# A change to a kernel

A Trainium2 kernel in raw Bass. Each change is traced through the code before it is run; then its result is given, and at the end why.

## The inputs

From the reference program:

~~~python
kernel_name = 'mk_adaln_d1_jaxref_r4_6c6e47'
_drawn_inputs = setup_inputs
def setup_inputs(seed: int=0):
    np.random.seed(seed)
    _w = jnp.asarray
    def _L0_attn_setup():
        import jax, jax.numpy as jnp
        import numpy as np
        D_MODEL = 256
        N_HEADS = 16
        HEAD_DIM = D_MODEL // N_HEADS
        NEG_INF = jnp.float32(-1e+30)
        def _alibi_causal_mask(S, dtype):
            q = jnp.arange(S)[:, None]
            k = jnp.arange(S)[None, :]
            return jnp.where(k <= q, -(q - k).astype(dtype), NEG_INF)
        key = jax.random.key(seed)
        ks = jax.random.split(key, 5)
        B, S, D = (4, 512, D_MODEL)
        scale = 1.0 / np.sqrt(D)
        x = jax.random.normal(ks[0], (B, S, D), dtype=jnp.float32)
        w_qkv = jax.random.normal(ks[1], (3 * D, D), dtype=jnp.float32) * scale
        b_qkv = jnp.zeros((3 * D,), dtype=jnp.float32)
        w_out = jax.random.normal(ks[2], (D, D), dtype=jnp.float32) * scale
        b_out = jnp.zeros((D,), dtype=jnp.float32)
        return {'x': x, 'w_qkv': w_qkv, 'b_qkv': b_qkv, 'w_out': w_out, 'b_out': b_out}
    _L0_attn_in = _L0_attn_setup()
    def _L0_ffn_setup():
        import jax, jax.numpy as jnp
        import numpy as np
        TOP_P = 0.3
        key = jax.random.key(seed)
        k1, k2, k3, k4 = jax.random.split(key, 4)
        B, S, D, H, E = (4, 1024, 256, 256, 8)
        x = jax.random.normal(k1, (B, S, D), dtype=jnp.float32)
        gate_W = jax.random.normal(k2, (E, D), dtype=jnp.float32) / np.float32(np.sqrt(D))
        expert_W = jax.random.normal(k3, (E, H, D), dtype=jnp.float32) / np.float32(np.sqrt(D))
        out_W = jax.random.normal(k4, (D, H), dtype=jnp.float32) / np.float32(np.sqrt(H))
        return {'x': x, 'gate_W': gate_W, 'expert_W': expert_W, 'out_W': out_W}
    _L0_ffn_in = _L0_ffn_setup()
    _L0_c = _w((lambda *s: np.random.randn(*s).astype(np.float32) * 0.05)(32, 256))
    _L0_wmod = _w((lambda *s: np.random.randn(*s).astype(np.float32) * 0.05)(256, 6 * 256) * 256 ** (-0.5))
    _d = {'L0_attn_x': _L0_attn_in['x'], 'L0_attn_w_qkv': _L0_attn_in['w_qkv'], 'L0_attn_b_qkv': _L0_attn_in['b_qkv'], 'L0_attn_w_out': _L0_attn_in['w_out'], 'L0_attn_b_out': _L0_attn_in['b_out'], 'L0_ffn_gate_W': _L0_ffn_in['gate_W'], 'L0_ffn_expert_W': _L0_ffn_in['expert_W'], 'L0_ffn_out_W': _L0_ffn_in['out_W'], 'L0_c': _L0_c, 'L0_wmod': _L0_wmod}
    _x0 = _d['L0_attn_x']
    _d['L0_attn_x'] = jax.random.normal(jax.random.fold_in(jax.random.key(seed), 1), (32, 512, 256), dtype=_x0.dtype)
    del _x0
    return _d
def setup_inputs(seed=0):
    import zlib
    import numpy as np
    out = dict(_drawn_inputs(seed))
    spreads = {'L0_attn_b_qkv': (0.0, 0.294), 'L0_attn_b_out': (0.0, 0.32)}
    factors = {}
    for name, (base, spread) in spreads.items():
        noise = np.random.default_rng([zlib.crc32(name.encode()), seed]).standard_normal(out[name].shape)
        drawn = base * np.exp(spread * noise) if base else spread * noise
        out[name] = jnp.asarray(drawn.astype(out[name].dtype))
    for name, factor in factors.items():
        out[name] = (out[name] * factor).astype(out[name].dtype)
    return out
~~~

## The kernel

This version passes the check below. Parts that the changes do not touch are left out, as marked.

~~~python
from contextlib import ExitStack
import numpy as np
import concourse.bass as bass
from concourse import mybir
F32 = mybir.dt.float32
F16 = mybir.dt.float16
BF16 = mybir.dt.bfloat16
ALU = mybir.AluOpType
ACT = mybir.ActivationFunctionType
AX = mybir.AxisListType
P = 128
WS = 16.0
FS = 4 * WS * WS
QONE = 64.0
EPS = 1e-5
TOP_P = 0.3
SLOTS = 16
PE_AT = {
    0: [(0, "out", 0, -2), (3, "ta", 0, 1)],
    1: [(0, "out", 1, -2), (3, "mt", 1, 0)],
    2: [(0, "ta", 1, 1), (2, "pv", 3, -1)],
    3: [],
# ... lines 23 to 35 left out
BANK = {("ta", 0): 1, ("ta", 1): 0, ("mt", 1): 1, ("qk", 0): 1, ("qk", 1): 0, ("t2", 0): 1, ("t2", 1): 0,
# ... lines 37 to 39 left out
ACT_AT = {
# ... lines 41 to 56 left out
DVE_AT = {
# ... lines 58 to 70 left out
POOL_AT = {
# ... lines 72 to 77 left out
SP_AT = {
# ... lines 79 to 87 left out
C_LOADS, Q_LOADS, W_LOADS, X_LOADS = 2, 3, 4, 6
SILU, SILU_T, MOD_A, WQKV, FIRST, MOD_B, WO_P, WEIGHTS, GAIN, ROWS = 3, 5, 7, 13, 15, 17, 19, 27, 35, 41
LATE = {("gate", 0): GAIN, ("moe", 0): GAIN + 2, ("moe", 1): GAIN + 4, ("moe", 2): ROWS}
PE_SILU_T, PE_MOD_A, PE_QKV, PE_MOD_B, PE_TURNED, PE_LATE = 1, 2, 2, 6, 7, 7
HALF = 64
PARTS = 48
MX_ROWS = 49
ST_ROWS = 50
STACK_DMAS = 4
NEG = -1e30
def build(nc, x, w_qkv, b_qkv, w_out, b_out, gate_w, expert_w, out_w, cond, wmod,
          ident_d, mask_d, kaug_d, qaug_d, out):
    NB, S, D = x.shape
    H, HD = 16, 16
    QT = S // P
    DC = D // P
    E = gate_w.shape[0]
    HP = H // 2
    assert (S, D, QT, DC) == (512, 256, 4, 2) and E == 8
    ctx = ExitStack()
    with ctx:
        def sb(name, shape, dt):
            return ctx.enter_context(nc.sbuf_tensor(name, shape, dt))
        def sem(name):
            return ctx.enter_context(nc.semaphore(name))
        def dram(name, shape, dt):
            return nc.dram_tensor(name, shape, dt, kind="Internal").ap()
        ps = ctx.enter_context(nc.psum_tensor("ps", [P, 8, 512], F32))
        ST, MX, MISC = 0, 3, 6
        ident = sb("ident", [P, P], F32)
# ... lines 118 to 137 left out
        xa = sb("xa", [P, QT, D], F32)
        xn_a = sb("xn_a", [P, QT, D], F32)
# ... lines 140 to 144 left out
        hf_a = sb("hf_a", [P, DC, S], F32)
        hh_a = sb("hh_a", [P, DC, S], F16)
        hl_a = sb("hl_a", [P, DC, S], F16)
        qk_st = sb("qk_st", [P, 2, 2, S], F16)
        ou = sb("ou", [P, 4, S], F32)
        oc = sb("oc", [P, DC, S], F32)
        zc = sb("zc", [64, P], F32)
        zr = sb("zr", [64, P], F32)
        rz = sb("rz", [P, DC, S], F32)
        om = sb("om", [P, DC, S], F32)
        oh = sb("oh", [P, DC, S], F16)
        ol = sb("ol", [P, DC, S], F16)
        xc = sb("xc", [P, QT, D], F32)
        xg = sb("xg", [P, QT, D], F32)
        ga_bc = sb("ga_bc", [P, 2, D], F32)
        gb_bc = sb("gb_bc", [P, D], F32)
        ot = sb("ot", [P, QT, D], F32)
        x1 = sb("x1", [P, QT, D], F32)
        xn_c = sb("xn_c", [P, QT, D], F32)
        st_c = sb("st_c", [P, QT, 6], F32)
        mv_c = sb("mv_c", [P, QT, 2], F32)
        ve_c = sb("ve_c", [P, QT], F32)
        nm_c = sb("nm_c", [P, QT], F32)
        rs_c = sb("rs_c", [P, QT], F32)
        hf_c = sb("hf_c", [P, DC, S], F32)
        hh_c = sb("hh_c", [P, DC, S], F16)
        hl_c = sb("hl_c", [P, DC, S], F16)
# ... lines 172 to 180 left out
        scl = sb("scl", [P, 2, QT], F32)
        z0 = sb("z0", [P, QT, D], F32)
        zs = sb("zs", [P, QT, D], F32)
        zg = sb("zg", [P, QT, D], F32)
        res = sb("res", [P, QT, D], F32)
# ... lines 186 to 223 left out
        def sm(name):
            if name not in s:
                s[name] = sem(name)
            return s[name]
        for name in ("ld_c", "ld_m", "ld_q", "ld_w", "ld_x", "set_dve", "set_pe", "set_act", "set_ready", "rows_stored", "kaug_loaded",
# ... lines 229 to 235 left out
                     "ol_ready", "out_ready", "ot_ready", "x1_ready", "xc_loaded", "ga_loaded", "xg_ready",
                     "lnc_stats", "lnc_aggr", "lnc_ready", "rsc_ready", "xnc_ready", "gb_loaded",
                     "t2_ready", "hfc_ready", "hhc_ready", "hlc_ready", "gate_ready", "gate_step", "gate_exp",
                     "scl_ready", "moe_ready", "z0_ready", "zs_ready", "zg_ready", "res_ready", "res_stored"):
            sm(name)
        def wait(eng, name, value):
            if value > 0:
                eng.wait_ge(s[name], value)
        READ = {"ta": ("hha_ready", 2), "qk": ("qk_lo", 4), "mt": ("nm_ready", 4), "t2": ("hhc_ready", 2),
                "gate": ("gate_step", 8), "moe": ("zs_ready", 4), "v": ("v_evicted", 2), "out": ("ot_ready", 2),
                "pv": ("ou_ready", 4)}
        def live(b):
            return 0 <= b < NB
        def iterations(eng, one, first=-2):
            for i in range(first, NB + 2):
                one(i)
        early = ("load_a", "bn_a", "ag_a", "norm_a")
        def play(i, t, table, steps, part=None, late={}):
            for place in range(4):
                for at, name, n, off in table.get(t, []):
                    if at == place and live(i + off) and not (name in early and i + off == 0):
                        steps[name](i + off, n)
                    elif at == place and i + off == -2 and (name, n) in late:
                        late[name, n]()
                if part is not None and place < 3:
                    part(i, t, place)
        SIDE = [(t, name, n, off) for t in range(SLOTS) for at, name, n, off in sorted(PE_AT.get(t, []), key=lambda x: x[0])]
        def before(name, n, b):
            at = [k for k, x in enumerate(SIDE) if x[1:3] == (name, n)][0]
            i = b - SIDE[at][3]
            for back in range(1, 3 * len(SIDE)):
                laps, k = divmod(at - back, len(SIDE))
                _, other, m, off = SIDE[k]
                if BANK[other, m] == BANK[name, n] and (live(i + off + laps) or i + off + laps == -2 and (other, m) in LATE):
                    return other, m, i + off + laps
            return None
        def max_at(i, t):
            return (i + 1, t - 8) if t >= 8 else (i, t + 8)
        CHUNK = [[(0, 0, 1), (1, 1, 1), (2, 2, 1), (3, 3, 1)], [(0, 1, 3), (2, 3, 1)], [(1, 2, 2)]]
        PCOL = {0: 4 * P, 1: 8 * P, 2: 7 * P}
        BLOCKS = [4, 4, 2]
        MX_AT = [(0, 5), (11, 1), (7, 1)]
        MOVES = [6, 2, 2]
        ROWS_AT = [[(0, 0, 1, 0), (1, 1, 1, 1), (2, 2, 1, 2), (3, 3, 1, 3)], [(3, 0, 3, 1), (2, 1, 1, 0)],
                   [(1, 0, 1, 0), (2, 0, 1, 1)]]
        def mask_key(u):
            return mk[:, u * P:(u + 1) * P]
        EYE = mk[:, 4 * P:4 * P + 4 * HALF]
        @block.sync
        def _(sp):
# ... lines 286 to 333 left out
            def load_aug(b, g):
                wait(sp, "nm_ready", b * 4 + g + 1)
                sp.dma_start(qs[MX_ROWS::HALF, 2 * g:2 * g + 2, :].rearrange("j a (t q) -> j (a t) q", t=QT),
                             negm[:]).then_inc(s["aug_loaded"], 16)
            def store_ou(b, g):
                wait(sp, "ou_ready", b * 4 + g + 1)
                wait(sp, "oc_loaded", b * 16)
                wait(sp, "zc_loaded", b * 16)
                sp.dma_start(ou_d[P * g:P * (g + 1), :], ou[:, g, :]).then_inc(s["ou_stored"], 16)
            def load_z(b, _):
                wait(sp, "ou_stored", (b + 1) * 64)
                wait(sp, "zr_ready", b)
                sp.dma_start(zc[:], ou_d.rearrange("(h r) (u t) -> h r u t", r=32, u=4)[:, 16]).then_inc(
                    s["zc_loaded"], 16)
            def load_o(b, _):
                wait(sp, "ou_stored", (b + 1) * 64)
                wait(sp, "om_ready", b * 2)
                src = ou_d.rearrange("(h r) t -> r h t", r=32)[0:HD]
                sp.dma_start(oc[:].rearrange("p c t -> p (c t)"), src).then_inc(s["oc_loaded"], 16)
            def store_rz(b, _):
                wait(sp, "zr_ready", b + 1)
                wait(sp, "rz_loaded", b * 16)
                sp.dma_start(rz_d.rearrange("h (u t) -> (h u) t", u=4), zr[:]).then_inc(s["rz_stored"], 16)
            def load_rz(b, _):
                wait(sp, "rz_stored", (b + 1) * 16)
                wait(sp, "om_ready", b * 2)
                src = rz_d.rearrange("(o h) t -> o h t", o=1).broadcast_to([HD, H, S])
                sp.dma_start(rz[:].rearrange("p c t -> p (c t)"), src).then_inc(s["rz_loaded"], 16)
            def load_c(b, _):
                wait(sp, "xg_ready", b)
                sp.dma_start(xc[:], x[b].rearrange("(t p) d -> p t d", p=P)).then_inc(s["xc_loaded"], 16)
            def load_ga(b, _):
                if b == 0:
                    wait(sp, "set_dve", ROWS)
                    sp.dma_start(rows_d, mrow).then_inc(s["rows_stored"], 16)
                wait(sp, "ot_ready", b * 2)
                wait(sp, "rows_stored", 16)
                src = rows_d[b:b + 1, 0:2 * D].rearrange("o (k d) -> o k d", k=2).broadcast_to([P, 2, D])
                sp.dma_start(ga_bc[:], src).then_inc(s["ga_loaded"], 16)
            def load_gb(b, _):
                wait(sp, "zg_ready", b * 2)
                wait(sp, "rows_stored", 16)
                sp.dma_start(gb_bc[:], rows_d[b:b + 1, 2 * D:3 * D].broadcast_to([P, D])).then_inc(
                    s["gb_loaded"], 16)
            def store_res(b, _):
                wait(sp, "res_ready", (b + 1) * 2)
                sp.dma_start(out[b].rearrange("(t p) d -> p t d", p=P), res[:]).then_inc(s["res_stored"], 16)
            steps = dict(load_stack=load_stack, store_ou=store_ou, load_gb=load_gb, load_aug=load_aug, load_c=load_c,
                         store_qk=store_qk, load_a=load_a, load_z=load_z, load_o=load_o, load_ga=load_ga, store_rz=store_rz,
                         load_rz=load_rz, store_res=store_res)
            def one(i):
                for t in range(SLOTS):
                    play(i, t, SP_AT, steps)
            iterations(sp, one)
            wait(sp, "res_stored", NB * 16)
        @block.tensor
        def _(pe):
            mm = nc.tensor.matmul
# ... lines 392 to 426 left out
            def products(dst, pairs):
                for n, (a, b) in enumerate(pairs):
                    x_ = mm(dst, a, b, start=(n == 0), stop=(n == len(pairs) - 1))
                return x_
            def to(name, n, b):
                prev = before(name, n, b)
                if prev is not None:
                    pname, pn, pb = prev
                    if pb == -2:
                        wait(pe, "set_dve", LATE[pname, pn])
                        return ps[:, MISC + BANK[name, n], :]
                    rd, per = READ[pname]
                    wait(pe, rd, pb * per + (2 if pname == "gate" else pn + 1))
                return ps[:, MISC + BANK[name, n], :]
            def gate_rows():
                dst = to("gate", 0, -2)
                pe.wait_ge(s["ld_x"], X_LOADS * 16)
                for n in range(2):
# ... lines 445 to 469 left out
            def t2(b, n):
                dst = to("t2", n, b)
                wait(pe, "xnc_ready", (b + 1) * QT)
                for t in range(QT):
                    x_ = nc.tensor.transpose(dst[:, t * P:(t + 1) * P], xn_c[:, t, n * P:(n + 1) * P], ident[:])
                x_.then_inc(s["t2_ready"], 1)
# ... lines 476 to 504 left out
            def out_(b, n):
                dst = to("out", n, b)
                wait(pe, "ol_ready", (b + 1) * 2)
                for u in range(2):
                    t = slice((2 * n + u) * P, (2 * n + u + 1) * P)
                    pairs = []
                    for c in range(DC):
                        pairs += [(oh[:, c, t], wo_hi[:, c, :]), (oh[:, c, t], wo_lo[:, c, :]),
                                  (ol[:, c, t], wo_hi[:, c, :])]
                    x_ = products(dst[:, u * D:(u + 1) * D], pairs)
                x_.then_inc(s["out_ready"], 1)
            def gate(b, _):
                dst = to("gate", 0, b)
                wait(pe, "hlc_ready", (b + 1) * 2)
                for u in range(QT):
                    t = slice(u * P, (u + 1) * P)
                    pairs = []
                    for c in range(DC):
                        pairs += [(hh_c[:, c, t], gw_hi[:, c, :]), (hh_c[:, c, t], gw_lo[:, c, :]),
                                  (hl_c[:, c, t], gw_hi[:, c, :])]
                    x_ = products(dst[:, u * E:(u + 1) * E], pairs)
                x_.then_inc(s["gate_ready"], 1)
            def moe(b, n):
                if (b, n) == (0, 0):
                    pe.wait_ge(s["set_dve"], ROWS)
                dst = to("moe", n, b)
                wait(pe, "hlc_ready", (b + 1) * 2)
                t = slice(n * P, (n + 1) * P)
                pairs = []
                for c in range(DC):
                    pairs += [(hh_c[:, c, t], moe_hi[:, c, :]), (hh_c[:, c, t], moe_lo[:, c, :]),
                              (hl_c[:, c, t], moe_hi[:, c, :])]
                products(dst, pairs).then_inc(s["moe_ready"], 1)
# ... lines 538 to 600 left out
                if (b, n) == (0, 1):
                    turn_weights()
            steps = dict(ta=ta, t2=t2, qk=qk_first, v=v_, mt=mt, out=out_, gate=gate, moe=moe, pv=weigh)
            def one(i):
                for t in range(SLOTS):
                    if (i, t) == (-1, 8):
                        pe.wait_ge(s["set_dve"], WEIGHTS)
                        pe.wait_ge(s["set_ready"], 2)
                        pe.wait_ge(s["kaug_loaded"], 64)
                    play(i, t, PE_AT, steps, both, late)
            iterations(pe, one)
        @block.scalar
        def _(act):
            act.wait_ge(s["ld_c"], C_LOADS * 16)
            nc.scalar.activation(c_exp, c_nat, ACT.Exp, scale=-1.0).then_inc(s["set_act"], 1)
            act.wait_ge(s["set_ready"], 2)
            act.wait_ge(s["set_dve"], MOD_A)
            def exp(b, h, n):
                if n == 0 and h % 4 == 0:
                    wait(act, "pv_done", b * 4 + h // 4 - 1)
                wait(act, "st_ready", b * 48 + 3 * h + n + 1)
                at, w = [(0, 512), (512, 512), (1024, 256)][n]
                nc.scalar.activation(prob[:, h % 8, at:at + w], ps[:, ST + n, 0:w], ACT.Exp,
                                     scale=1.0 / FS).then_inc(s["exp_done"], 1)
            def turned(name, ready, mod, hf, hh, hf_sem, hh_sem, hl_sem, users):
                def full(b, n):
                    wait(act, ready, b * 2 + n + 1)
                    wait(act, hl_sem, b * 2)
                    nc.scalar.activation(hf[:, n, :], ps[:, MISC + BANK[name, n], :], ACT.Identity,
                                         bias=modT[:, b, mod + 2 + n:mod + 3 + n],
                                         scale=modT[:, b, mod + n:mod + n + 1]).then_inc(s[hf_sem], 1)
                def high(b, n):
                    wait(act, ready, b * 2 + n + 1)
                    for user, per in users:
                        wait(act, user, b * per)
                    nc.scalar.activation(hh[:, n, :], ps[:, MISC + BANK[name, n], :], ACT.Identity,
                                         bias=modT[:, b, mod + 2 + n:mod + 3 + n],
                                         scale=modT[:, b, mod + n:mod + n + 1]).then_inc(s[hh_sem], 1)
                return full, high
            def qk_hi(b, n):
# ... lines 641 to 661 left out
            def z0_(b, n):
                wait(act, "moe_ready", b * 4 + n + 1)
                wait(act, "scl_ready", b + 1)
                wait(act, "zs_ready", b * 4)
                nc.scalar.activation(z0[:, n, :], ps[:, MISC + BANK["moe", n], 0:D], ACT.Copy,
                                     scale=scl[:, 0, n:n + 1]).then_inc(s["z0_ready"], 1)
            def sums_out(b, g):
                wait(act, "pv_done", b * 4 + g + 1)
                if g == 0:
                    wait(act, "ou_stored", b * 64)
                nc.scalar.activation(ou[:, g, :], ps[:, MISC + BANK["pv", g], :], ACT.Copy).then_inc(s["ou_ready"], 1)
            def gate_exp(b, _):
                wait(act, "gate_step", b * 8 + 2)
                wait(act, "gate_step", b * 8)
                nc.scalar.activation(gexp[:], gsub[:], ACT.Exp, scale=1.0 / WS).then_inc(s["gate_exp"], 1)
            def o_hi(b, c):
                wait(act, "om_ready", b * 2 + c + 1)
                wait(act, "out_ready", b * 2)
                wait(act, "ol_ready", b * 2)
                nc.scalar.activation(oh[:, c, :], om[:, c, :], ACT.Copy).then_inc(s["oh_ready"], 1)
            def one(i):
                if i == 0:
                    act.wait_ge(s["set_dve"], WEIGHTS)
                for t in range(SLOTS):
                    play(i, t, ACT_AT, steps, lambda i, t, n: live(i) and exp(i, t, n))
# ... lines 687 to 689 left out
                                  [("moe_ready", 4), ("gate_ready", 1)])
            steps = dict(hf_a=hf_a_, hh_a=hh_a_, hf_c=hf_c_, hh_c=hh_c_, qk_hi=qk_hi, vst=vst_, negm=negm_, z0=z0_,
                         ou=sums_out, gate_exp=gate_exp, oh=o_hi)
            iterations(act, one)
        @block.vector
        def _(dve):
            v = nc.vector
            k = [0]
            def step(ins):
                k[0] += 1
                ins.then_inc(s["set_dve"], 1)
                dve.wait_ge(s["set_dve"], k[0])
            def stats(xt, st, loaded, per, name, norm):
                def one_tile(b, t):
                    wait(dve, loaded, (b + 1) * 16 if per == 16 else b * 2 + t // 2 + 1)
                    wait(dve, norm, b * QT)
                    v.bn_stats(st[:, t, :], xt[:, t, :]).then_inc(s[name], 1)
                return one_tile
            def aggregate(st, mv, ve, nm, names, norm, rs):
                s_st, s_ag, s_rdy = names
                def whole(b, _):
# ... lines 711 to 725 left out
            def ot_(b, n):
                wait(dve, "out_ready", b * 2 + n + 1)
                wait(dve, "ga_loaded", (b + 1) * 16)
                wait(dve, "x1_ready", b * 2)
                v.tensor_tensor(ot[:, 2 * n:2 * n + 2, :], ps[:, MISC + BANK["out", n], :].rearrange("p (u d) -> p u d", u=2),
                                ga_bc[:, 0:1, :].broadcast_to([P, 2, D]), ALU.mult).then_inc(s["ot_ready"], 1)
            def zs_(b, n):
                wait(dve, "z0_ready", b * 4 + n + 1)
                wait(dve, "zg_ready", b * 2)
                v.scalar_tensor_tensor(zs[:, n, :], ps[:, MISC + BANK["moe", n], D:2 * D], scl[:, 1, n:n + 1], z0[:, n, :],
                                       ALU.mult, ALU.add).then_inc(s["zs_ready"], 1)
            def did(b, m):
                wait(dve, "gate_step", b * 8 + m)
            def spread8(a):
                return a[:].rearrange("p (t o) -> p t o", o=1).broadcast_to([P, QT, E])
            def gate_max(b, _):
                lg = ps[:, MISC + BANK["gate", 0], 0:QT * E].rearrange("p (t e) -> p t e", t=QT)
                wait(dve, "gate_ready", b + 1)
                v.tensor_reduce(gmax[:], lg, AX.X, ALU.max).then_inc(s["gate_step"], 1)
                did(b, 1)
                v.tensor_tensor(gsub[:], lg, spread8(gmax), ALU.subtract).then_inc(s["gate_step"], 1)
            def gate_sum(b, _):
                wait(dve, "gate_exp", b + 1)
# ... lines 749 to 768 left out
            def gate_rest(b, _):
                gate_sum(b, 0)
                gate_p(b, 0)
                gate_count(b, 0)
                gate_scale(b, 0)
# ... lines 774 to 784 left out
                v.tensor_reduce(mxt[:, g, :], mxp[:, g % 2].rearrange("p h (m k) -> p (h m) k", k=4), AX.X,
                                ALU.max).then_inc(s["mxt_ready"], 1)
            def invert(b, _):
                wait(dve, "zc_loaded", (b + 1) * 16)
                wait(dve, "rz_stored", b * 16)
                v.reciprocal(zr[:], zc[:]).then_inc(s["zr_ready"], 1)
            steps = dict(
                bn_a=stats(xa, st_a, "xa_loaded", 16, "lna_stats", "xna_ready"),
# ... lines 793 to 870 left out
                step(v.tensor_tensor(bo_bc, ps[0:NB, MISC + BANK["moe", 2], 0:D], bo_bc, ALU.add))
# ... lines 872 to 881 left out
            steps["qk_lo"] = qk_lo_first
            def one(i):
                for t in range(SLOTS):
                    bm, pos = max_at(i, t)
                    play(i, t, DVE_AT, steps, lambda i, t, n: live(bm) and maxima(bm, pos, n), late)
            iterations(dve, one)
        @block.gpsimd
        def _(pool):
            q = nc.gpsimd
            def norm(b, xt, xn, ve, nm, rs, ready, rs_sem, xn_sem, turned_sem):
                wait(pool, ready, (b + 1) * 2)
                q.tensor_tensor(rs[:], ve[:], neg_half[:], ALU.pow).then_inc(s[rs_sem], 1)
                wait(pool, rs_sem, b + 1)
                wait(pool, turned_sem, b * 2)
                for t in range(QT):
                    q.tensor_scalar(xn[:, t, :], xt[:, t, :], nm[:, t:t + 1], rs[:, t:t + 1], ALU.add,
                                    ALU.mult).then_inc(s[xn_sem], 1)
            def lo_part(hf_sem, hh_sem, hl_sem, hf, hh, hl, users):
                def low(b, n):
                    wait(pool, hh_sem, b * 2 + n + 1)
                    for name, per in users:
                        wait(pool, name, b * per)
                    q.tensor_tensor(hl[:, n, :], hf[:, n, :], hh[:, n, :], ALU.subtract).then_inc(s[hl_sem], 1)
                return low
# ... lines 906 to 916 left out
                q.tensor_tensor(om[:, c, :], oc[:, c, :], rz[:, c, :], ALU.mult).then_inc(s["om_ready"], 1)
            def o_lo(b, c):
                wait(pool, "oh_ready", b * 2 + c + 1)
                wait(pool, "out_ready", b * 2)
                q.tensor_tensor(ol[:, c, :], om[:, c, :], oh[:, c, :], ALU.subtract).then_inc(s["ol_ready"], 1)
            def add_bias(b, _):
                wait(pool, "xc_loaded", (b + 1) * 16)
                wait(pool, "ga_loaded", (b + 1) * 16)
                wait(pool, "x1_ready", b * 2)
                q.tensor_tensor(xg[:], xc[:], ga_bc[:, 1:2, :].broadcast_to([P, QT, D]), ALU.add).then_inc(s["xg_ready"], 1)
            def residual(b, n):
                wait(pool, "ot_ready", b * 2 + n + 1)
                wait(pool, "xg_ready", b + 1)
                wait(pool, "lnc_stats", b * QT)
                wait(pool, "xnc_ready", b * QT)
                wait(pool, "res_ready", b * 2)
                q.tensor_tensor(x1[:, 2 * n:2 * n + 2, :], ot[:, 2 * n:2 * n + 2, :], xg[:, 2 * n:2 * n + 2, :],
                                ALU.add).then_inc(s["x1_ready"], 1)
            def finish(b, n):
                wait(pool, "zs_ready", b * 4 + 2 * n + 2)
                wait(pool, "gb_loaded", (b + 1) * 16)
                wait(pool, "res_ready", b * 2)
                t = slice(2 * n, 2 * n + 2)
                q.tensor_tensor(zg[:, t, :], zs[:, t, :], gb_bc[:].rearrange("p (o d) -> p o d", o=1).broadcast_to([P, 2, D]),
                                ALU.mult).then_inc(s["zg_ready"], 1)
                wait(pool, "zg_ready", b * 2 + n + 1)
                wait(pool, "res_stored", b * 16)
                q.tensor_tensor(res[:, t, :], zg[:, t, :], x1[:, t, :], ALU.add).then_inc(s["res_ready"], 1)
            def one(i):
                for t in range(SLOTS):
                    play(i, t, POOL_AT, steps)
# ... lines 948 to 956 left out
            q.memset(va[:], 1.0)
            q.memset(mxp[:], -3e38).then_inc(s["set_ready"], 1)
            pool.wait_ge(s["set_ready"], 2)
            iterations(pool, one)
_INS = ["L0_attn_x", "L0_attn_w_qkv", "L0_attn_b_qkv", "L0_attn_w_out", "L0_attn_b_out", "L0_ffn_gate_W",
        "L0_ffn_expert_W", "L0_ffn_out_W", "L0_c", "L0_wmod"]
def constants():
    at = np.arange(P)
# ... lines 965 to 967 left out
    eye = np.tile(np.where(row[:, None] == np.arange(HALF)[None, :], 1.0, 0.0), (1, 4))
    mask = np.concatenate([*keys, *queries, eye], axis=1).astype(np.float32)
    kaug = np.full((2, 8, 512), FS, np.float16)
    kaug[0] = np.arange(512) * (FS / QONE)
    qaug = np.full((1, 8, 512), QONE, np.float16)
    return {"ident": np.eye(P, dtype=np.float32), "mask": mask, "kaug": kaug, "qaug": qaug}
def kernel(**inputs):
    import concourse.bacc as bacc
    from concourse.bass_utils import run_bass_kernel_spmd
# ... lines 977 to 979 left out
    args = [nc.dram_tensor(f"in_{name}", a.shape, mybir.dt.from_np(a.dtype), kind="ExternalInput").ap()
            for name, a in arrays.items()]
    shape = arrays["L0_attn_x"].shape
    out = nc.dram_tensor("out_0", shape, F32, kind="ExternalOutput").ap()
# ... lines 984 to 987 left out
~~~

## The check

Each version is built for the chip and then run in the instruction-level simulator with its race detector on. The run must end, and the outputs must be finite and agree with the reference within bounds. A version can fail by a data race, a semaphore race, a deadlock, NaN or inf, wrong values, a read of memory that it has not written, or a refusal by the build. The simulator fills memory that was never written with NaN and refuses most reads of bytes that still belong to an earlier tile.

## Change 1, to the kernel above

~~~diff
--- before.py
+++ after.py
@@ -96,7 +96,7 @@
 STACK_DMAS = 4
 NEG = -1e30
 def build(nc, x, w_qkv, b_qkv, w_out, b_out, gate_w, expert_w, out_w, cond, wmod,
-          ident_d, mask_d, kaug_d, qaug_d, out):
+          ident_d, mask_d, kaug_d, qaug_d, sel_d, out):
     NB, S, D = x.shape
     H, HD = 16, 16
     QT = S // P
@@ -160,6 +160,8 @@
         gb_bc = sb("gb_bc", [P, D], F32)
         ot = sb("ot", [P, QT, D], F32)
         x1 = sb("x1", [P, QT, D], F32)
+        x1_last = xn_a
+        sel = xa[:].rearrange("p a b -> p (a b)")[0:HALF, :]
         xn_c = sb("xn_c", [P, QT, D], F32)
         st_c = sb("st_c", [P, QT, 6], F32)
         mv_c = sb("mv_c", [P, QT, 2], F32)
@@ -236,7 +238,7 @@
                      "ol_ready", "out_ready", "ot_ready", "x1_ready", "xc_loaded", "ga_loaded", "xg_ready",
                      "lnc_stats", "lnc_aggr", "lnc_ready", "rsc_ready", "xnc_ready", "gb_loaded",
                      "t2_ready", "hfc_ready", "hhc_ready", "hlc_ready", "gate_ready", "gate_step", "gate_exp",
-                     "scl_ready", "moe_ready", "z0_ready", "zs_ready", "zg_ready", "res_ready", "res_stored"):
+                     "scl_ready", "sel_loaded", "zb_ready", "zg_last", "res_last", "moe_ready", "z0_ready", "zs_ready", "zg_ready", "res_ready", "res_stored"):
             sm(name)
         def wait(eng, name, value):
             if value > 0:
@@ -244,11 +246,18 @@
         READ = {"ta": ("hha_ready", 2), "qk": ("qk_lo", 4), "mt": ("nm_ready", 4), "t2": ("hhc_ready", 2),
                 "gate": ("gate_step", 8), "moe": ("zs_ready", 4), "v": ("v_evicted", 2), "out": ("ot_ready", 2),
                 "pv": ("ou_ready", 4)}
+        LAST = NB - 1
+        LAST_BANK = {("out", 0): 3, ("out", 1): 4, ("t2", 0): 5, ("t2", 1): 2, ("gate", 0): 5, ("moe", 0): 0,
+                     ("moe", 1): 1, ("moe", 2): 3, ("moe", 3): 4}
+        def bank_of(name, n, b):
+            return LAST_BANK[name, n] if b == LAST and (name, n) in LAST_BANK else MISC + BANK[name, n]
         def live(b):
             return 0 <= b < NB
-        def iterations(eng, one, first=-2):
-            for i in range(first, NB + 2):
+        def iterations(eng, one, drain=None, end=0):
+            for i in range(-2, NB + end if drain else NB + 2):
                 one(i)
+            if drain:
+                drain()
         early = ("load_a", "bn_a", "ag_a", "norm_a")
         def play(i, t, table, steps, part=None, late={}):
             for place in range(4):
@@ -266,6 +275,8 @@
             for back in range(1, 3 * len(SIDE)):
                 laps, k = divmod(at - back, len(SIDE))
                 _, other, m, off = SIDE[k]
+                if (other, m) in LAST_BANK and i + off + laps == LAST:
+                    continue
                 if BANK[other, m] == BANK[name, n] and (live(i + off + laps) or i + off + laps == -2 and (other, m) in LATE):
                     return other, m, i + off + laps
             return None
@@ -335,34 +346,60 @@
                 wait(sp, "nm_ready", b * 4 + g + 1)
                 sp.dma_start(qs[MX_ROWS::HALF, 2 * g:2 * g + 2, :].rearrange("j a (t q) -> j (a t) q", t=QT),
                              negm[:]).then_inc(s["aug_loaded"], 16)
+            def last_sums(g):
+                wait(sp, "ou_ready", LAST * 4 + g + 1)
+                wait(sp, "om_ready", LAST * 2)
+                wait(sp, "zr_ready", LAST)
+                sp.dma_start(zc[HD * g:HD * (g + 1), :], ou[HD::32, g, :].rearrange("j (u t) -> j u t", u=QT)).then_inc(
+                    s["zc_loaded"], 16)
+                for j in range(4):
+                    sp.dma_start(oc[2 * g + j // 2::8, j % 2, :], ou[32 * j:32 * j + HD, g, :]).then_inc(
+                        s["oc_loaded"], 16)
             def store_ou(b, g):
+                if b == LAST:
+                    if g < 3:
+                        last_sums(g)
+                    return
                 wait(sp, "ou_ready", b * 4 + g + 1)
                 wait(sp, "oc_loaded", b * 16)
                 wait(sp, "zc_loaded", b * 16)
                 sp.dma_start(ou_d[P * g:P * (g + 1), :], ou[:, g, :]).then_inc(s["ou_stored"], 16)
             def load_z(b, _):
+                if b == LAST:
+                    return
                 wait(sp, "ou_stored", (b + 1) * 64)
                 wait(sp, "zr_ready", b)
                 sp.dma_start(zc[:], ou_d.rearrange("(h r) (u t) -> h r u t", r=32, u=4)[:, 16]).then_inc(
                     s["zc_loaded"], 16)
             def load_o(b, _):
+                if b == LAST:
+                    return
                 wait(sp, "ou_stored", (b + 1) * 64)
                 wait(sp, "om_ready", b * 2)
                 src = ou_d.rearrange("(h r) t -> r h t", r=32)[0:HD]
                 sp.dma_start(oc[:].rearrange("p c t -> p (c t)"), src).then_inc(s["oc_loaded"], 16)
             def store_rz(b, _):
+                if b == LAST:
+                    return
                 wait(sp, "zr_ready", b + 1)
                 wait(sp, "rz_loaded", b * 16)
                 sp.dma_start(rz_d.rearrange("h (u t) -> (h u) t", u=4), zr[:]).then_inc(s["rz_stored"], 16)
             def load_rz(b, _):
+                if b == LAST:
+                    return
                 wait(sp, "rz_stored", (b + 1) * 16)
                 wait(sp, "om_ready", b * 2)
                 src = rz_d.rearrange("(o h) t -> o h t", o=1).broadcast_to([HD, H, S])
                 sp.dma_start(rz[:].rearrange("p c t -> p (c t)"), src).then_inc(s["rz_loaded"], 16)
             def load_c(b, _):
+                if b == LAST:
+                    wait(sp, "xna_ready", NB * QT)
+                    sp.dma_start(sel, sel_d).then_inc(s["sel_loaded"], 16)
                 wait(sp, "xg_ready", b)
                 sp.dma_start(xc[:], x[b].rearrange("(t p) d -> p t d", p=P)).then_inc(s["xc_loaded"], 16)
             def load_ga(b, _):
+                if b == LAST:
+                    last_sums(3)
                 if b == 0:
                     wait(sp, "set_dve", ROWS)
                     sp.dma_start(rows_d, mrow).then_inc(s["rows_stored"], 16)
@@ -376,6 +413,14 @@
                 sp.dma_start(gb_bc[:], rows_d[b:b + 1, 2 * D:3 * D].broadcast_to([P, D])).then_inc(
                     s["gb_loaded"], 16)
             def store_res(b, _):
+                if b == LAST:
+                    wait(sp, "res_ready", b * 2 + 1)
+                    sp.dma_start(out[b, 0:2 * P].rearrange("(t p) d -> p t d", p=P), res[:, 0:2, :]).then_inc(
+                        s["res_stored"], 16)
+                    wait(sp, "res_last", 1)
+                    sp.dma_start(out[b, 2 * P:].rearrange("(t p) d -> p t d", p=P), res[:, 2:4, :]).then_inc(
+                        s["res_stored"], 16)
+                    return
                 wait(sp, "res_ready", (b + 1) * 2)
                 sp.dma_start(out[b].rearrange("(t p) d -> p t d", p=P), res[:]).then_inc(s["res_stored"], 16)
             steps = dict(load_stack=load_stack, store_ou=store_ou, load_gb=load_gb, load_aug=load_aug, load_c=load_c,
@@ -385,7 +430,7 @@
                 for t in range(SLOTS):
                     play(i, t, SP_AT, steps)
             iterations(sp, one)
-            wait(sp, "res_stored", NB * 16)
+            wait(sp, "res_stored", (NB + 1) * 16)
         @block.tensor
         def _(pe):
             mm = nc.tensor.matmul
@@ -429,6 +474,8 @@
                     x_ = mm(dst, a, b, start=(n == 0), stop=(n == len(pairs) - 1))
                 return x_
             def to(name, n, b):
+                if b == LAST and (name, n) in LAST_BANK:
+                    return ps[:, LAST_BANK[name, n], :]
                 prev = before(name, n, b)
                 if prev is not None:
                     pname, pn, pb = prev
@@ -438,6 +485,16 @@
                     rd, per = READ[pname]
                     wait(pe, rd, pb * per + (2 if pname == "gate" else pn + 1))
                 return ps[:, MISC + BANK[name, n], :]
+            def halves_c(b):
+                return (hh_a, hl_a) if b == LAST else (hh_c, hl_c)
+            def spread_z(b):
+                wait(pe, "zr_ready", b + 1)
+                wait(pe, "sel_loaded", 16)
+                for c in range(DC):
+                    for u in range(QT):
+                        at = (c * QT + u) * P
+                        x_ = mm(ps[:, c, u * P:(u + 1) * P], sel[:, at:at + P], zr[:], start=True, stop=True)
+                x_.then_inc(s["zb_ready"], 1)
             def gate_rows():
                 dst = to("gate", 0, -2)
                 pe.wait_ge(s["ld_x"], X_LOADS * 16)
@@ -514,6 +571,7 @@
                     x_ = products(dst[:, u * D:(u + 1) * D], pairs)
                 x_.then_inc(s["out_ready"], 1)
             def gate(b, _):
+                hh_c, hl_c = halves_c(b)
                 dst = to("gate", 0, b)
                 wait(pe, "hlc_ready", (b + 1) * 2)
                 for u in range(QT):
@@ -527,6 +585,7 @@
             def moe(b, n):
                 if (b, n) == (0, 0):
                     pe.wait_ge(s["set_dve"], ROWS)
+                hh_c, hl_c = halves_c(b)
                 dst = to("moe", n, b)
                 wait(pe, "hlc_ready", (b + 1) * 2)
                 t = slice(n * P, (n + 1) * P)
@@ -601,6 +660,26 @@
                 if (b, n) == (0, 1):
                     turn_weights()
             steps = dict(ta=ta, t2=t2, qk=qk_first, v=v_, mt=mt, out=out_, gate=gate, moe=moe, pv=weigh)
+            def drain():
+                b = LAST
+                weigh(b, 3)
+                out_(b - 1, 0)
+                out_(b - 1, 1)
+                spread_z(b)
+                t2(b - 1, 0)
+                t2(b - 1, 1)
+                out_(b, 0)
+                out_(b, 1)
+                gate(b - 1, 0)
+                moe(b - 1, 0)
+                moe(b - 1, 1)
+                t2(b, 0)
+                t2(b, 1)
+                moe(b - 1, 2)
+                moe(b - 1, 3)
+                gate(b, 0)
+                for n in range(QT):
+                    moe(b, n)
             def one(i):
                 for t in range(SLOTS):
                     if (i, t) == (-1, 8):
@@ -608,7 +687,7 @@
                         pe.wait_ge(s["set_ready"], 2)
                         pe.wait_ge(s["kaug_loaded"], 64)
                     play(i, t, PE_AT, steps, both, late)
-            iterations(pe, one)
+            iterations(pe, one, drain)
         @block.scalar
         def _(act):
             act.wait_ge(s["ld_c"], C_LOADS * 16)
@@ -622,18 +701,20 @@
                 at, w = [(0, 512), (512, 512), (1024, 256)][n]
                 nc.scalar.activation(prob[:, h % 8, at:at + w], ps[:, ST + n, 0:w], ACT.Exp,
                                      scale=1.0 / FS).then_inc(s["exp_done"], 1)
-            def turned(name, ready, mod, hf, hh, hf_sem, hh_sem, hl_sem, users):
+            def turned(name, ready, mod, hf_, hh_, hf_sem, hh_sem, hl_sem, users):
                 def full(b, n):
+                    hf = hf_a if b == LAST else hf_
                     wait(act, ready, b * 2 + n + 1)
                     wait(act, hl_sem, b * 2)
-                    nc.scalar.activation(hf[:, n, :], ps[:, MISC + BANK[name, n], :], ACT.Identity,
+                    nc.scalar.activation(hf[:, n, :], ps[:, bank_of(name, n, b), :], ACT.Identity,
                                          bias=modT[:, b, mod + 2 + n:mod + 3 + n],
                                          scale=modT[:, b, mod + n:mod + n + 1]).then_inc(s[hf_sem], 1)
                 def high(b, n):
+                    hh = hh_a if b == LAST else hh_
                     wait(act, ready, b * 2 + n + 1)
                     for user, per in users:
                         wait(act, user, b * per)
-                    nc.scalar.activation(hh[:, n, :], ps[:, MISC + BANK[name, n], :], ACT.Identity,
+                    nc.scalar.activation(hh[:, n, :], ps[:, bank_of(name, n, b), :], ACT.Identity,
                                          bias=modT[:, b, mod + 2 + n:mod + 3 + n],
                                          scale=modT[:, b, mod + n:mod + n + 1]).then_inc(s[hh_sem], 1)
                 return full, high
@@ -663,7 +744,7 @@
                 wait(act, "moe_ready", b * 4 + n + 1)
                 wait(act, "scl_ready", b + 1)
                 wait(act, "zs_ready", b * 4)
-                nc.scalar.activation(z0[:, n, :], ps[:, MISC + BANK["moe", n], 0:D], ACT.Copy,
+                nc.scalar.activation(z0[:, n, :], ps[:, bank_of("moe", n, b), 0:D], ACT.Copy,
                                      scale=scl[:, 0, n:n + 1]).then_inc(s["z0_ready"], 1)
             def sums_out(b, g):
                 wait(act, "pv_done", b * 4 + g + 1)
@@ -690,7 +771,24 @@
                                   [("moe_ready", 4), ("gate_ready", 1)])
             steps = dict(hf_a=hf_a_, hh_a=hh_a_, hf_c=hf_c_, hh_c=hh_c_, qk_hi=qk_hi, vst=vst_, negm=negm_, z0=z0_,
                          ou=sums_out, gate_exp=gate_exp, oh=o_hi)
-            iterations(act, one)
+            def drain():
+                b = LAST
+                sums_out(b, 3)
+                o_hi(b, 0)
+                o_hi(b, 1)
+                for n in range(2):
+                    hf_c_(b - 1, n)
+                    hh_c_(b - 1, n)
+                gate_exp(b - 1, 0)
+                for n in range(2):
+                    hf_c_(b, n)
+                    hh_c_(b, n)
+                    z0_(b - 1, 2 * n)
+                    z0_(b - 1, 2 * n + 1)
+                gate_exp(b, 0)
+                for n in range(QT):
+                    z0_(b, n)
+            iterations(act, one, drain)
         @block.vector
         def _(dve):
             v = nc.vector
@@ -699,9 +797,14 @@
                 k[0] += 1
                 ins.then_inc(s["set_dve"], 1)
                 dve.wait_ge(s["set_dve"], k[0])
-            def stats(xt, st, loaded, per, name, norm):
+            def stats(xt_, st, loaded, per, name, norm):
                 def one_tile(b, t):
-                    wait(dve, loaded, (b + 1) * 16 if per == 16 else b * 2 + t // 2 + 1)
+                    if b == LAST and per == 2:
+                        xt = x1_last
+                        wait(dve, loaded, b * 2 + 2)
+                    else:
+                        xt = xt_
+                        wait(dve, loaded, (b + 1) * 16 if per == 16 else b * 2 + t // 2 + 1)
                     wait(dve, norm, b * QT)
                     v.bn_stats(st[:, t, :], xt[:, t, :]).then_inc(s[name], 1)
                 return one_tile
@@ -727,19 +830,19 @@
                 wait(dve, "out_ready", b * 2 + n + 1)
                 wait(dve, "ga_loaded", (b + 1) * 16)
                 wait(dve, "x1_ready", b * 2)
-                v.tensor_tensor(ot[:, 2 * n:2 * n + 2, :], ps[:, MISC + BANK["out", n], :].rearrange("p (u d) -> p u d", u=2),
+                v.tensor_tensor(ot[:, 2 * n:2 * n + 2, :], ps[:, bank_of("out", n, b), :].rearrange("p (u d) -> p u d", u=2),
                                 ga_bc[:, 0:1, :].broadcast_to([P, 2, D]), ALU.mult).then_inc(s["ot_ready"], 1)
             def zs_(b, n):
                 wait(dve, "z0_ready", b * 4 + n + 1)
                 wait(dve, "zg_ready", b * 2)
-                v.scalar_tensor_tensor(zs[:, n, :], ps[:, MISC + BANK["moe", n], D:2 * D], scl[:, 1, n:n + 1], z0[:, n, :],
+                v.scalar_tensor_tensor(zs[:, n, :], ps[:, bank_of("moe", n, b), D:2 * D], scl[:, 1, n:n + 1], z0[:, n, :],
                                        ALU.mult, ALU.add).then_inc(s["zs_ready"], 1)
             def did(b, m):
                 wait(dve, "gate_step", b * 8 + m)
             def spread8(a):
                 return a[:].rearrange("p (t o) -> p t o", o=1).broadcast_to([P, QT, E])
             def gate_max(b, _):
-                lg = ps[:, MISC + BANK["gate", 0], 0:QT * E].rearrange("p (t e) -> p t e", t=QT)
+                lg = ps[:, bank_of("gate", 0, b), 0:QT * E].rearrange("p (t e) -> p t e", t=QT)
                 wait(dve, "gate_ready", b + 1)
                 v.tensor_reduce(gmax[:], lg, AX.X, ALU.max).then_inc(s["gate_step"], 1)
                 did(b, 1)
@@ -785,7 +888,7 @@
                 v.tensor_reduce(mxt[:, g, :], mxp[:, g % 2].rearrange("p h (m k) -> p (h m) k", k=4), AX.X,
                                 ALU.max).then_inc(s["mxt_ready"], 1)
             def invert(b, _):
-                wait(dve, "zc_loaded", (b + 1) * 16)
+                wait(dve, "zc_loaded", b * 16 + (64 if b == LAST else 16))
                 wait(dve, "rz_stored", b * 16)
                 v.reciprocal(zr[:], zc[:]).then_inc(s["zr_ready"], 1)
             steps = dict(
@@ -884,16 +987,89 @@
                 for t in range(SLOTS):
                     bm, pos = max_at(i, t)
                     play(i, t, DVE_AT, steps, lambda i, t, n: live(bm) and maxima(bm, pos, n), late)
-            iterations(dve, one)
+            def last_om(c):
+                b = LAST
+                wait(dve, "oc_loaded", b * 16 + 256)
+                wait(dve, "zb_ready", 1)
+                wait(dve, "oh_ready", b * 2)
+                wait(dve, "ol_ready", b * 2)
+                v.tensor_tensor(om[:, c, :], oc[:, c, :], ps[:, c, :], ALU.mult).then_inc(s["om_ready"], 1)
+            def last_ol(c):
+                b = LAST
+                wait(dve, "oh_ready", b * 2 + c + 1)
+                wait(dve, "out_ready", b * 2)
+                v.tensor_tensor(ol[:, c, :], om[:, c, :], oh[:, c, :], ALU.subtract).then_inc(s["ol_ready"], 1)
+            def last_x1(n):
+                b = LAST
+                wait(dve, "ot_ready", b * 2 + n + 1)
+                wait(dve, "xg_ready", b + 1)
+                v.tensor_tensor(x1_last[:, 2 * n:2 * n + 2, :], ot[:, 2 * n:2 * n + 2, :], xg[:, 2 * n:2 * n + 2, :],
+                                ALU.add).then_inc(s["x1_ready"], 1)
+            def last_xn(t):
+                b = LAST
+                wait(dve, "rsc_ready", b + 1)
+                wait(dve, "lnc_ready", (b + 1) * 2)
+                wait(dve, "t2_ready", b * 2)
+                v.tensor_scalar(xn_c[:, t, :], x1_last[:, t, :], nm_c[:, t:t + 1], rs_c[:, t:t + 1], ALU.add,
+                                ALU.mult).then_inc(s["xnc_ready"], 1)
+            def last_hl(n):
+                wait(dve, "hhc_ready", LAST * 2 + n + 1)
+                v.tensor_tensor(hl_a[:, n, :], hf_a[:, n, :], hh_a[:, n, :], ALU.subtract).then_inc(s["hlc_ready"], 1)
+            def last_finish(n):
+                b = LAST
+                wait(dve, "zs_ready", b * 4 + 2 * n + 2)
+                wait(dve, "gb_loaded", (b + 1) * 16)
+                wait(dve, "res_ready", b * 2)
+                t = slice(2 * n, 2 * n + 2)
+                v.tensor_tensor(zg[:, t, :], zs[:, t, :], gb_bc[:].rearrange("p (o d) -> p o d", o=1).broadcast_to([P, 2, D]),
+                                ALU.mult).then_inc(s["zg_last"], 1)
+                wait(dve, "zg_last", 1)
+                wait(dve, "res_stored", b * 16)
+                v.tensor_tensor(res[:, t, :], zg[:, t, :], x1_last[:, t, :], ALU.add).then_inc(s["res_last"], 1)
+            def drain():
+                b = LAST
+                ot_(b - 1, 0)
+                invert(b, 0)
+                ot_(b - 1, 1)
+                steps["bn_c"](b - 1, 0)
+                steps["bn_c"](b - 1, 1)
+                last_om(0)
+                last_om(1)
+                steps["bn_c"](b - 1, 2)
+                steps["bn_c"](b - 1, 3)
+                steps["ag_c"](b - 1, 0)
+                last_ol(1)
+                ot_(b, 0)
+                ot_(b, 1)
+                last_x1(1)
+                for t in range(QT):
+                    steps["bn_c"](b, t)
+                steps["ag_c"](b, 0)
+                last_xn(2)
+                last_xn(3)
+                gate_max(b - 1, 0)
+                gate_rest(b - 1, 0)
+                zs_(b - 1, 0)
+                last_hl(0)
+                zs_(b - 1, 1)
+                last_hl(1)
+                zs_(b - 1, 2)
+                zs_(b - 1, 3)
+                gate_max(b, 0)
+                gate_rest(b, 0)
+                for n in range(QT):
+                    zs_(b, n)
+                last_finish(1)
+            iterations(dve, one, drain)
         @block.gpsimd
         def _(pool):
             q = nc.gpsimd
-            def norm(b, xt, xn, ve, nm, rs, ready, rs_sem, xn_sem, turned_sem):
+            def norm(b, xt, xn, ve, nm, rs, ready, rs_sem, xn_sem, turned_sem, tiles=QT):
                 wait(pool, ready, (b + 1) * 2)
                 q.tensor_tensor(rs[:], ve[:], neg_half[:], ALU.pow).then_inc(s[rs_sem], 1)
                 wait(pool, rs_sem, b + 1)
                 wait(pool, turned_sem, b * 2)
-                for t in range(QT):
+                for t in range(tiles):
                     q.tensor_scalar(xn[:, t, :], xt[:, t, :], nm[:, t:t + 1], rs[:, t:t + 1], ALU.add,
                                     ALU.mult).then_inc(s[xn_sem], 1)
             def lo_part(hf_sem, hh_sem, hl_sem, hf, hh, hl, users):
@@ -932,7 +1108,14 @@
                 wait(pool, "res_ready", b * 2)
                 q.tensor_tensor(x1[:, 2 * n:2 * n + 2, :], ot[:, 2 * n:2 * n + 2, :], xg[:, 2 * n:2 * n + 2, :],
                                 ALU.add).then_inc(s["x1_ready"], 1)
+            def last_x1(n):
+                b = LAST
+                wait(pool, "ot_ready", b * 2 + n + 1)
+                wait(pool, "xg_ready", b + 1)
+                q.tensor_tensor(x1_last[:, 2 * n:2 * n + 2, :], ot[:, 2 * n:2 * n + 2, :], xg[:, 2 * n:2 * n + 2, :],
+                                ALU.add).then_inc(s["x1_ready"], 1)
             def finish(b, n):
+                x1_ = x1_last if b == LAST else x1
                 wait(pool, "zs_ready", b * 4 + 2 * n + 2)
                 wait(pool, "gb_loaded", (b + 1) * 16)
                 wait(pool, "res_ready", b * 2)
@@ -941,7 +1124,7 @@
                                 ALU.mult).then_inc(s["zg_ready"], 1)
                 wait(pool, "zg_ready", b * 2 + n + 1)
                 wait(pool, "res_stored", b * 16)
-                q.tensor_tensor(res[:, t, :], zg[:, t, :], x1[:, t, :], ALU.add).then_inc(s["res_ready"], 1)
+                q.tensor_tensor(res[:, t, :], zg[:, t, :], x1_[:, t, :], ALU.add).then_inc(s["res_ready"], 1)
             def one(i):
                 for t in range(SLOTS):
                     play(i, t, POOL_AT, steps)
@@ -957,7 +1140,19 @@
             q.memset(va[:], 1.0)
             q.memset(mxp[:], -3e38).then_inc(s["set_ready"], 1)
             pool.wait_ge(s["set_ready"], 2)
-            iterations(pool, one)
+            def drain():
+                b = LAST
+                add_bias(b, 0)
+                steps["norm_c"](b - 1, 0)
+                o_lo(b, 0)
+                steps["hl_c"](b - 1, 0)
+                steps["hl_c"](b - 1, 1)
+                last_x1(0)
+                norm(b, x1_last, xn_c, ve_c, nm_c, rs_c, "lnc_ready", "rsc_ready", "xnc_ready", "t2_ready", tiles=2)
+                finish(b - 1, 0)
+                finish(b - 1, 1)
+                finish(b, 0)
+            iterations(pool, one, drain, -1)
 _INS = ["L0_attn_x", "L0_attn_w_qkv", "L0_attn_b_qkv", "L0_attn_w_out", "L0_attn_b_out", "L0_ffn_gate_W",
         "L0_ffn_expert_W", "L0_ffn_out_W", "L0_c", "L0_wmod"]
 def constants():
@@ -970,7 +1165,9 @@
     kaug = np.full((2, 8, 512), FS, np.float16)
     kaug[0] = np.arange(512) * (FS / QONE)
     qaug = np.full((1, 8, 512), QONE, np.float16)
-    return {"ident": np.eye(P, dtype=np.float32), "mask": mask, "kaug": kaug, "qaug": qaug}
+    at8 = np.arange(8)[None, :, None]
+    sel = (np.arange(HALF)[:, None, None] == 8 * (at[None, None, :] % 8) + at8).astype(np.float32).reshape(HALF, 8 * P)
+    return {"ident": np.eye(P, dtype=np.float32), "mask": mask, "kaug": kaug, "qaug": qaug, "sel": sel}
 def kernel(**inputs):
     import concourse.bacc as bacc
     from concourse.bass_utils import run_bass_kernel_spmd
~~~

### Trace

1. The hunks, in order.
 - `build` gains `sel_d`, and `constants` gains `sel` [64, 1024].
 - `x1_last` is a new name for `xn_a`. `sel` is a view of 64 partitions of `xa`.
 - New semaphores: `sel_loaded`, `zb_ready`, `zg_last`, `res_last`.
 - `LAST_BANK` and `bank_of` give batch `LAST` = 31 the physical banks 0 to 5. `iterations` stops early and calls a `drain`, and `before` skips moved entries.
 - SP: `last_sums` does direct `ou` to `zc`/`oc` copies, the `sel` load sits in `load_c`, and the last store is split.
 - PE: `to` returns early for LAST. `spread_z` writes banks 0 and 1, `gate`/`moe` read `hh_a`/`hl_a`, and there is a `drain`.
 - ACT: `turned` writes `hf_a`/`hh_a` for LAST, `z0_` uses `bank_of`, and there is a `drain`.
 - DVE: `stats`, `ot_`, `zs_`, `gate_max` and `invert` are adapted, `last_*` helpers are new, and there is a `drain`.
 - Pool: `norm` gets `tiles`, plus `last_x1`, `finish` and a `drain` with end -1.

2. Layout of `zc`. The old load puts (h, u) in row 4h+u. The new one sends `ou[HD::32, g, :]` (partitions 16, 48, 80, 112) to `zc[16g:16g+16]`, so row 16g+4j+u with h = 4g+j, which is the same row. Three copies come from `store_ou` and the fourth from `load_ga`, 64 increments in all. `invert` waits for 31*16+64, the full total, so no partial count can satisfy it.

3. Layout of `oc`. The old flat destination has 1024 elements per partition, so p = 8r + h//2 and c = h%2. The new `oc[2*g + j//2::8, j%2, :]` gives p = 8r+2g+j//2 and c = j%2, which agrees. Sixteen DMAs give 256, and `last_om` waits for `b * 16 + 256`. The partition stride sits in dim 0 on both sides.

4. Does `sel` pick the right reciprocal? Old `rz` at (p, c) holds head h = 2(p%8)+c, whose `zr` row is 4h+u = 8(p%8)+4c+u. The constant tests k == 8*(p%8)+at8 with at8 = c*4+u, and `at = (c * QT + u) * P` selects that block. It agrees. The stationary operand is [64, 128] and the moving one [64, 128], both fp32. Each bank receives four 128-column products, each with start and stop, so clearing bits hurts nothing.

5. Who still uses banks 0 and 1 at `spread_z`? It waits for `zr_ready` 32, which follows `zc_loaded`, `ou_ready`, `pv_done` and the exps of batch 31. The score readers are finished. `last_om` reads one PSUM operand and one SBUF operand, which VectorE allows.

6. Is `xa` free for `sel`? The wait is `xna_ready` >= NB*QT = 128, so all normalising reads are past. Is `xn_a` free as `x1_last`? Its reader `ta(31)` is before `out_(31)` on PE, and the Trainium skill's TensorE page says that matmuls complete in program order. `ot_ready` follows `out_ready`, so it closes.

7. `hf_a`, `hh_a`, `hl_a` for batch 31: readers of the old data are the qk/v products of batch 31, ahead of `t2(31)` on PE. ACT waits for `t2_ready`, and DVE's `last_hl` waits for `hhc_ready`. Closed.

8. The pool runs i = -2..30, then `add_bias(31)`, which waits for `x1_ready` >= 62. `residual(30)` is absent from the drain, so it has to be in `POOL_AT` with an offset of at least 0. That table is left out, so nothing is claimed from it.

9. Now the drain queues against each other. ACT, after `gate_exp(30)`:
 `hf_c_(31,0)`, `hh_c_(31,0)`, `z0_(30,0)`, `z0_(30,1)`, `hf_c_(31,1)`, `hh_c_(31,1)`, `z0_(30,2)`, `z0_(30,3)`.
 PE: `moe(30,0)`, `moe(30,1)`, `t2(31,0)`, `t2(31,1)`, `moe(30,2)`, `moe(30,3)`.
 DVE: `gate_max(30)`, `gate_rest(30)`, `zs_(30,0)`, `last_hl(0)`, `zs_(30,1)`, and so on.

10. What does `hh_c_(31,0)` wait for? `high` executes `for user, per in users: wait(act, user, b * per)` without a case for LAST. The printed tail of the c call is `[("moe_ready", 4), ("gate_ready", 1)]`. With b = 31 this is `moe_ready` >= 124. `moe` increments once per (b, n), so 124 means that `moe(30,3)` has completed.

11. Can `moe(30,2)` and `moe(30,3)` finish without ACT going further? Batch 30 is not LAST, so `to` takes the ordinary path through `before`. It writes `MISC + BANK` with MISC = 6 and `ps` of 8 banks, so only BANK 0 or 1 exists. Four moe outputs share two banks. Nearest earlier live users at that place: ta/qk/v/mt entries would be batches past 31, and `continue` skips LAST's own out/t2/gate/moe. For `moe(30,3)` the previous user of its bank is then an earlier moe of batch 30. Then `wait(pe, rd, pb * per + pn + 1)` asks for `zs_ready` of at least 121.

12. Could something else be the nearest user? `pv` 3 of batch 31 (slot 2, off -1) is live there, but the drain puts `weigh(b, 3)` first of all, before `out_(30)`, and the moes follow t2 and gate. `gate` likewise comes before all four in the drain. Full `BANK` and `PE_AT` are left out, but for both moe 2 and moe 3 to avoid a moe predecessor, another user would have to stand between the moes in `SIDE`.

13. `zs_ready` 121 is `zs_(30,0)`, which waits for `z0_ready` >= 121. That increment is made by `z0_(30,0)`, queued on ACT behind `hh_c_(31,0)`. If the predecessor is moe 1 or 2, the needed `z0_` is later still.
 The cycle is: ACT `hh_c_(31,0)` waits for `moe(30,3)` on PE. PE waits for a `zs_(30,·)` on DVE. DVE waits for a `z0_(30,·)` on ACT, behind the blocked instruction. The Trainium skill's TensorE page gives ACT and DVE strict FIFO queues and reorders only LDWEIGHTS on PE, so nothing passes the block.

14. Did the old order have this? There z0 came from `ACT_AT` places, whose order is left out. The new wait order is fixed in the printed drain, so the old one does not matter.

15. Could a race appear earlier? Out(31) in banks 3 and 4, t2(31) in 5 and 2, gate(31) in 5 behind `hlc_ready` 64, moe(31) in 0, 1, 3, 4 behind the readers of `om` and `ot`: each is ordered by a chain through the same batch. `store_res(31)` issues its first half after `res_ready` 63, which itself followed `res_stored` 496. `last_finish(1)` uses its own semaphores and the other half of `res`. No race is found ahead of step 13.

16. Weighing: the layouts, constants and new bank uses hold. The three-engine cycle of step 13 is met on every schedule near the end of the run, unless hidden table entries separate the moes. The forecast is a hang with the last two batches unfinished.

Verdict before the run: it deadlocks (chance of passing: 7 in 100).

### Result

The version deadlocked.

~~~text
DeadlockException: Deadlock detected!
simulate(): machine quiescent with 5 timeline(s) still parked — deadlock:
  Core 0: DVE waits for ACT, ACT waits for PE, PE waits for DVE.
  Core 0: DVE is stuck at I-38815 (EventSemaphore, just before kernel.py:838): z0_ready (Sem179) is 120 and must be >= 121. ACT I-32192 (Activation, kernel.py:747) would add 1, but comes 3 instructions after I-32187, where ACT is stuck; 7 more instructions would add to it.
  Core 0: ACT is stuck at I-32187 (EventSemaphore, just before kernel.py:717): moe_ready (Sem178) is 122 and must be >= 124. PE I-25982 (Matmult, kernel.py:474) would add 1, but comes 6 instructions after I-25976, where PE is stuck; 5 more instructions would add to it.
  Core 0: PE is stuck at I-25976 (EventSemaphore, just before kernel.py:474): zs_ready (Sem180) is 120 and must be >= 122. DVE I-38816 (TensorScalarPtr, kernel.py:838) would add 1, but comes 1 instruction after I-38815, where DVE is stuck; 7 more instructions would add to it.
  Core 0: SP is stuck at I-3119 (DMACopy, kernel.py:425): res_ready (Sem182) is 60 and must be >= 62. PL I-41672 (TensorTensor, kernel.py:1127) would add 1, but comes 3 instructions after I-41668, where PL is stuck; 2 more instructions would add to it.
  Core 0: PL is stuck at I-41668 (EventSemaphore, just before kernel.py:1123): zs_ready (Sem180) is 120 and must be >= 122. DVE I-38816 (TensorScalarPtr, kernel.py:838) would add 1, but comes 1 instruction after I-38815, where DVE is stuck; 7 more instructions would add to it.
~~~

## Trying a fix

Steps 10 and 13 found this cycle: ACT holds at `moe_ready` 122 of 124, PE at `zs_ready` 120 of 122, DVE at `z0_ready` 120 of 121. For LAST, `high` writes `hh_a`, so the repair must drop only the `hh_c` users' waits.

~~~diff
--- before.py
+++ after.py
@@ -713,6 +713,7 @@
                     hh = hh_a if b == LAST else hh_
                     wait(act, ready, b * 2 + n + 1)
-                    for user, per in users:
-                        wait(act, user, b * per)
+                    if hh is hh_:
+                        for user, per in users:
+                            wait(act, user, b * per)
                     nc.scalar.activation(hh[:, n, :], ps[:, bank_of(name, n, b), :], ACT.Identity,
                                          bias=modT[:, b, mod + 2 + n:mod + 3 + n],
~~~

The redirected write keeps its `t2_ready` wait, and `t2(31)` follows the batch 31 readers of `hh_a` on PE. ACT can then reach `z0_(30,0)` and `z0_(30,1)`, releasing `zs_` and the remaining moes. The a call keeps its waits, since there `hh is hh_`. The main risk is a race or wait in the batch 31 tail, which the deadlock hid; its printed counts and bank reuse appear consistent, so passing is likely. Chance of passing: 85 in 100.

The patched version passed the check.

The run confirms that dropping the `users` waits where `hh` is not `hh_` ends the deadlock, and that no race or wrong value showed in the tail of batch 31; the patched version was not run on a chip. The patch cures the fault, gives up no overlap and keeps the change whole. That the batch 31 readers of `hh_a` precede `t2(31)` rests partly on the left-out `PE_AT`. One of those readers, the `lo_part` subtraction, runs on Pool and not on PE, and its order before `t2(31)` rests on left-out lines too.

## Why change 1 failed

A reuse wait belongs to the buffer that is written. The `users` list guards `hh_c` against the previous batch's readers; batch 31 writes `hh_a`, so it protects nothing there. Before the change every batch wrote `hh_c`, so the wait guarded the buffer that was written, and `z0_` took its place from `ACT_AT`.

The rule is in the code and the message: three in-order queues wait on each other. The Trainium skill's page on debugging hangs lists unsatisfiable semaphore waits as a cause, so a chip would hang too (not run).

The trace in hindsight. The forecast was right. Step 10 decided it, with `moe_ready` >= 124 against the ACT order of step 9; step 13 closed the same three-engine cycle that the message names.

Step 7 is incomplete: it names "the qk/v products" as readers for `hf_a` as well, while the printed `lo_part` subtraction is what reads the full-precision buffer, and it reads the high half as well.

Steps 11 and 12 left the bank predecessor open because `BANK` and `PE_AT` are partly left out. The drain order that step 12 cites does not decide it, since `before` walks `SIDE`. The message settles it: `zs_ready` 122 points to moe 1 as predecessor, and `moe_ready` 122 shows PE stopped at moe(30,2), one product earlier than the moe(30,3) case worked there. Step 8 rests on the left-out `POOL_AT`. The patched version supports steps 2 to 6 and 15 in the simulator only.

To carry over. When a batch is redirected to other buffers and queues are reordered by hand, recompute every inherited reuse wait for that batch, and check that the increment it needs does not depend on an instruction queued behind the wait on the same engine.
